# A change to a kernel

A Trainium2 kernel in raw Bass. Each change is traced through the code before it is run; then its result is given, and at the end why.

## The inputs

From the reference program:

~~~python
kernel_name = 'mk_gnn_resnorm_d4_gnn_r32_3d9787'
~~~

The reference program's inputs, by name, type and shape:

~~~text
x: float32 [3125, 32]
src: int32 [100000]
dst: int32 [100000]
edge_type_86: int32 [100000]
edge_weight: float32 [100000]
edge_weight1: float32 [100000, 1]
L0_gnn_Wq: float32 [32, 32]
L0_gnn_Wk: float32 [32, 32]
L0_gnn_Wv: float32 [32, 32]
L0_gnn_Wo: float32 [32, 32]
L1_gnn_weight: float32 [16, 32, 32]
L1_gnn_w_comp: float32 [86, 16]
L1_gnn_self_loop_weight: float32 [32, 32]
L1_gnn_A1_w: float32 [32, 32]
L1_gnn_A1_b: float32 [32]
L1_gnn_A2_w: float32 [32, 32]
L1_gnn_A2_b: float32 [32]
L1_gnn_rel_emb: float32 [86, 32]
L3_gnn_Wl: float32 [3, 32, 256]
L3_gnn_bl: float32 [3, 256]
L3_gnn_Wr: float32 [3, 32, 256]
L3_gnn_br: float32 [3, 256]
L3_gnn_att: float32 [3, 8, 32]
L3_gnn_conv_bias: float32 [3, 32]
L3_gnn_bn_gamma: float32 [3, 32]
L3_gnn_bn_beta: float32 [3, 32]
~~~

## The kernel

This version passes the check below. Parts that the changes do not touch are left out, as marked.

~~~python
from contextlib import ExitStack
import concourse.bass as bass
from concourse import mybir
F32 = mybir.dt.float32
BF16 = mybir.dt.bfloat16
F16 = mybir.dt.float16
I32 = mybir.dt.int32
U32 = mybir.dt.uint32
ALU = mybir.AluOpType
ACT = mybir.ActivationFunctionType
AX = mybir.AxisListType
P = 128
D = 32
N, E = 3125, 100000
K = 4
GE = K * P
NB = -(-N // P)
NP = NB * P
TAIL = N - (NB - 1) * P
RING = 4
G = -(-((E + NB * (GE - 1)) // GE) // RING) * RING
SL = G * GE
RUN = SL // P
# ... lines 24 to 33 stand in the diff
W3 = H3 * D
TAB3 = W3 + D + H3
ROW3 = W3 + H3
LEAK = 0.2
PE_ADDS = 1
ACC0 = D + H0
ACC1 = NBASE * D + D
ACC3 = W3 + 2 * H3 + 1
# ... lines 42 to 47 stand in the diff
    def __call__(self, name):
        if name not in self.made:
            self.made[name] = self.nc.alloc_semaphore(name=f"{self.tag}_{name}")
        return self.made[name]
def need(eng, sem, value):
    if not isinstance(value, int) or value > 0:
        eng.wait_ge(sem, value)
def groups(eng, body, turns=G // RING):
    for i in range(2):
        for u in range(RING):
            body(i, u)
    with eng.Fori(2, turns, 1) as i:
        for u in range(RING):
            body(i, u)
class Mem:
    pass
def allocate(nc, ctx):
    m = Mem()
    def sb(name, shape, dt=F32):
        t = ctx.enter_context(nc.sbuf_tensor(name, shape, dt))
        return t
    m.ident = sb("ident", [P, P])
    m.ident_b = sb("ident_b", [P, P], BF16)
    m.iota_b = sb("iota_b", [P, P], BF16)
    m.iota_row = sb("iota_row", [P, P])
    m.ones = sb("ones", [P, P])
    m.upper = sb("upper", [NB, NB])
    m.src_i = sb("src_i", [P, G + 2 * RING, K], I32)
# ... lines 76 to 82 left out
    m.X = sb("X", [P, NB, D])
    m.Y = sb("Y", [P, NB, D])
    m.Z = sb("Z", [P, NB, D])
    m.XT = sb("XT", [D + 1, NP])
    rows = sb("rows", [P, max(NB * ROW3, G * K * H3)])
    m.rows = rows
    m.probs = rows[:, 0:G * K * H3]
    m.R = rows[:, 0:NB * ROW3].rearrange("p (b w) -> p b w", b=NB)
    m.Rr = rows[:, 0:NB * D].rearrange("p (b w) -> p b w", b=NB)
    at = NB * D
    m.type_in = rows[:, at:at + RING * K * TYPE_W].rearrange("p (n k w) -> p n k w", n=RING, k=K)
    at += RING * K * TYPE_W
# ... lines 95 to 112 stand in the diff
    m.work = sb("work", [P, 2, K * ACC1])
    m.red = sb("red", [P, 2, K * H3])
    m.lin = sb("lin", [P, 2, K * H3])
    m.lg = sb("lg", [P, RING, K * H3])
    m.xl = sb("xl", [P, RING, K, D])
    m.a1 = sb("a1", [P, 2, 4, K])
# ... lines 119 to 131 stand in the diff
    m.small = sb("small", [P, 5, NB, H3])
    m.line = sb("line", [P, 4, NB])
    m.c8 = sb("c8", [P, 6, H3])
    m.r8 = sb("r8", [H3, 4, P])
    m.bnv = sb("bnv", [P, 4, D])
# ... lines 137 to 147 left out
    m.w1b = sb("w1b", [P, 4, D])
    m.w1s = sb("w1s", [D, D])
    m.relt = sb("relt", [NREL, D + NBASE])
    m.col = sb("col", [P, 8])
# ... lines 152 to 160 stand in the diff
    m.first_d = dram("first_d", [SL])
# ... lines 162 to 168 stand in the diff
    m.prob_d = {n: dram(f"prob_{n}", [SL, h]) for n, h in soft}
    m.max_d = {n: dram(f"max_{n}", [SL, h]) for n, h in soft}
    return m
def edge_counts(m):
    b = m.big
    dst_i, dst_f = b[0:EP, 0:EF].bitcast(I32), b[0:EP, EF:2 * EF]
    below = [b[0:EP, (2 + n) * EF:(3 + n) * EF] for n in range(2)]
    return dst_i, dst_f, below, b[0:EP, 4 * EF:4 * EF + NB + 1]
def constants(nc, m, a):
    with ExitStack() as ctx:
        s = Stage(nc, "const")
        block = ctx.enter_context(nc.Block())
# ... lines 181 to 207 left out
        def _(dve):
            nc.vector.memset(m.X[:, NB - 1, :], 0.0).then_inc(s("xzero"), 1)
            nc.vector.memset(m.ones[:, :], 1.0).then_inc(s("ones"), 1)
# ... lines 211 to 215 left out
            dve.wait_ge(s("dst"), 16)
            dst_i, dst_f, below, counts = edge_counts(m)
            nc.vector.tensor_copy(dst_f, dst_i).then_inc(s("dst_f"), 1)
            dve.wait_ge(s("dst_f"), 1)
# ... lines 220 to 252 left out
        def _(pe):
            pe.wait_ge(s("ones"), 1)
            pe.wait_ge(s("brow"), 3)
            nc.tensor.matmul(m.psC[:, 0, 0:3 * D], m.ones[0:1, :], m.brow[:, :, W3:W3 + D], start=True, stop=True
                             ).then_inc(s("spread"), 1)
# ... lines 258 to 275 left out
        def _(sp):
            sp.dma_start(edge_counts(m)[0], a["dst"][0:E].rearrange("(p f) -> p f", p=EP)).then_inc(s("dst"), 16)
            sp.wait_ge(s("xzero"), 1)
            for n, (dst, src) in enumerate(LOADS):
                sp.dma_start(dst, src, allow_slow_non_contiguous=True).then_inc(s("loads"), 16)
            sp.wait_ge(s("loads"), 16 * len(LOADS))
def cut(nc, m, a):
    b = m.big
    counts = edge_counts(m)[3]
    at = 4 * EF + 32
# ... lines 286 to 292 left out
    def slots(n, w=1):
# ... lines 294 to 297 left out
    first, nxt, t1, ng, g0, g1, off, num = (col[0:NB, n:n + 1] for n in range(8))
# ... lines 299 to 301 left out
        block = ctx.enter_context(nc.Block())
# ... lines 303 to 317 left out
            def step(ins):
                n[0] += 1
                ins.then_inc(s("v"), 1)
                dve.wait_ge(s("v"), n[0])
# ... lines 322 to 343 left out
            dve.sem_inc(s("masks"), 1)
# ... lines 345 to 361 left out
            dve.sem_inc(s("keys"), 1)
        @block.gpsimd
        def _(pool):
            nc.gpsimd.iota(g_no, [[1, G]], base=0, channel_multiplier=0, allow_small_or_imprecise_dtypes=True)
            nc.gpsimd.iota(num, [[0, 1]], base=0, channel_multiplier=1,
                           allow_small_or_imprecise_dtypes=True).then_inc(s("iota"), 1)
            loads(pool, "pool")
# ... lines 369 to 374 left out
            nc.tensor.matmul(m.psC[0:NB, 0, 2:3], m.upper[:, :], ng, start=True, stop=True).then_inc(s("sums"), 1)
# ... lines 376 to 378 left out
            nc.tensor.matmul(m.psC[:, 1, 0:G], bcol, mask, start=True, stop=True).then_inc(s("sums"), 1)
        @block.sync
        def _(sp):
            loads(sp, "sp")
            sp.wait_ge(s("keys"), 1)
            sp.dma_start(m.key_d[1:SL + 1].rearrange("(g p k) -> p g k", p=P, k=K), slot_f).then_inc(s("out"), 16)
            sp.dma_start(m.key_d[0:1].rearrange("(a k) -> a k", a=1), m.guard[:, :]).then_inc(s("out"), 16)
            sp.dma_start(m.key_d[SL + 1:SL + 2].rearrange("(a k) -> a k", a=1), m.guard[:, :]).then_inc(s("out"), 16)
            sp.wait_ge(s("out"), 48)
        @block.scalar
        def _(act):
            loads(act, "act")
# ... lines 391 to 393 left out
        block = ctx.enter_context(nc.Block())
# ... lines 395 to 406 left out
        def _(dve):
            dve.wait_ge(s("keys"), 48)
            nc.vector.tensor_tensor(f1, own, prev, ALU.not_equal)
            nc.vector.tensor_tensor(f2, own, nxt_k, ALU.not_equal).then_inc(s("flags"), 1)
            dve.wait_ge(s("flags"), 1)
            nc.vector.tensor_scalar(m.new_seg[:, :], f1, -BIG, None, ALU.mult)
            nc.vector.tensor_scalar(m.end_seg[:, :], f2, -BIG, None, ALU.mult)
def tables(nc, m, name, sources, dests, tab, side, layer=None):
# ... lines 415 to 417 left out
    rows = sources.shape[0]
    steps = [range(b, min(b + 4, NB)) for b in range(0, NB, 4)]
    parts = 4
    ends = [(n + 1) * NB // parts for n in range(parts)]
    def bank(b, n):
        return m.psA[:, b % 2, n * 512:n * 512 + (sources, dests)[n].shape[1]]
    with ExitStack() as ctx:
        s = Stage(nc, f"tab_{name}")
        block = ctx.enter_context(nc.Block())
        @block.tensor
        def _(pe):
            def turn(n):
                need(pe, s("copied"), n - 1)
                for b in steps[n]:
                    at = (b - steps[n][0]) * P
                    ins = nc.tensor.transpose(m.psT[0:D, n % 2, at:at + P], m.X[:, b, :], m.ident[:, :])
                ins.then_inc(s("turned"), 1)
# ... lines 435 to 444 left out
        def _(act):
            def copy_turned(n):
                bs = steps[n]
# ... lines 448 to 451 left out
            for b in range(NB):
# ... lines 453 to 455 left out
                tab(out[:, b, :], bank(b, 0)).then_inc(s("tab"), 1)
                if gat:
                    act.wait_ge(s("made_side"), b + 1)
                    side(b, bank(b, 1)).then_inc(s("side"), 1)
        @block.vector
        def _(dve):
            if w > W3 or name == "r":
                lo = W3 + H3 if w > W3 else 0
                nc.vector.tensor_copy(out[:, :, lo:lo + D], m.X[:, :, :]).then_inc(s("x"), 1)
# ... lines 465 to 468 left out
            for b in range(0 if gat else NB):
                dve.wait_ge(s("made_side"), b + 1)
                side(b, bank(b, 1)).then_inc(s("side"), 1)
        @block.sync
        def _(sp):
            view = m.table_d[name].rearrange("(b p) w -> p b w", p=P)
            sp.wait_ge(s("x"), 1)
            for lo, hi in zip([0] + ends, ends):
                sp.wait_ge(s("tab"), hi)
                sp.dma_start(view[:, lo:hi, :], out[:, lo:hi, :]).then_inc(s("out"), 16)
            sp.wait_ge(s("out"), 16 * parts)
def normalised(nc, m, tag, addends):
    with ExitStack() as ctx:
        s = Stage(nc, f"ln_{tag}")
        block = ctx.enter_context(nc.Block())
        mean, var = m.line[:, 0, :], m.line[:, 1, :]
        wide = [P, NB, D]
        @block.vector
        def _(dve):
            n = [0]
            def step(ins):
                n[0] += 1
                ins.then_inc(s("v"), 1)
                dve.wait_ge(s("v"), n[0])
            total = addends[0]
            for t in addends[1:]:
                step(nc.vector.tensor_tensor(m.Z[:, :, :], total[:, :, :], t[:, :, :], ALU.add))
                total = m.Z
# ... lines 497 to 500 left out
            step(nc.vector.tensor_tensor(m.X[:, :, :], m.Z[:, :, :], m.Z[:, :, :], ALU.mult))
            step(nc.vector.tensor_reduce(var, m.X[:, :, :], AX.X, ALU.add))
            dve.sem_inc(s("var"), 1)
            dve.wait_ge(s("root"), 1)
            step(nc.vector.reciprocal(var, var))
            nc.vector.tensor_tensor(m.X[:, :, :], m.Z[:, :, :], var.unsqueeze(2).to_broadcast(wide), ALU.mult)
        @block.scalar
# ... lines 508 to 517 stand in the diff
            g = i * RING + u
            if u == 1:
                for v in range(RING):
                    need(pool, s(f"rows{v}"), 16 * K * i)
                indices(i + 1, 1 - odd)
            need(pool, used, g - RING + 1)
            if stored:
# ... lines 525 to 527 left out
            for k in range(K):
                pool.indirect_dma_start(m.gx[:, u, k, 0:w], None, table,
                                        bass.IndirectOffsetOnAxis(
                                            m.gi[:, odd, u * K + k:u * K + k + 1].bitcast(U32), 0)
                                        ).then_inc(s(f"rows{u}"), 16)
    turns = tiles // (K * RING)
# ... lines 534 to 540 left out
def one_hot(nc, m, g, slot, half_width=False):
    to, pattern = (m.oh_b, m.iota_b) if half_width else (m.oh, m.iota_row)
# ... lines 543 to 548 left out
def add_up(nc, m, dve, g, w, ps, s, blk=None):
    if blk is None:
        blk = block_of(m, dve, g)
    dve.wait_ge(s("added"), g + 1)
# ... lines 553 to 558 left out
def logits(nc, m, name, heads, cols, layer):
# ... lines 560 to 562 left out
    at = w - D
# ... lines 564 to 569 left out
    with ExitStack() as ctx:
        s = Stage(nc, f"log_{name}")
        block = ctx.enter_context(nc.Block())
        @block.gpsimd
        def _(pool):
            gather(nc, m, s, pool, m.table_d[name], w, s("read"), True)
        @block.vector
        def _(dve):
# ... lines 578 to 598 left out
            def products(g, slot):
                half = slot % 2
                apart, whole = K - PE_ADDS, K
# ... lines 602 to 658 left out
            def turn(g, half):
                act.wait_ge(s("turned"), g + 1)
                need(act, s("projected"), g - 1)
                nc.scalar.copy(m.ohT[:, half, :], turned_b(half)).then_inc(s("ohT"), 1)
# ... lines 663 to 752 left out
            def store(i, u):
                g = i * RING + u
                sp.wait_ge(s("logits"), g + 1)
                sp.dma_start(lview[bass.ds(g, 1)].rearrange("a p w -> (a p) w"), m.lg[:, u, 0:K * heads]
                             ).then_inc(s(f"lg{u}"), 16)
# ... lines 758 to 778 left out
    wide = RUN * heads
# ... lines 780 to 789 left out
        block = ctx.enter_context(nc.Block())
# ... lines 791 to 802 left out
            def step(ins):
                n[0] += 1
                ins.then_inc(s("v"), 1)
                dve.wait_ge(s("v"), n[0])
# ... lines 807 to 848 left out
        def _(act):
            for c in range(PARTS):
                act.wait_ge(s("shifted"), c + 1)
                nc.scalar.activation(cut(L, c), cut(L, c), ACT.Exp).then_inc(s("exp"), 1)
# ... lines 853 to 857 left out
                nc.tensor.transpose(m.psT[0:heads, 0, P:2 * P], flag, m.ident[:, :]).then_inc(s("rows"), 1)
                pe.wait_ge(s("carries"), back + 1)
                nc.tensor.transpose(m.psT[:, 1, 0:heads], carry_r, m.ident[0:heads, 0:heads]).then_inc(s("cols"), 1)
def weighted_sums(nc, m, name, heads, acc_w):
    gat = name != "t"
    cols = heads * D if gat else D
    extras = 3 if gat else 1
    parts, turns = 4, G // RING
    ends = (turns // 10, turns // 3, 2 * turns // 3, turns)
# ... lines 867 to 875 left out
        block = ctx.enter_context(nc.Block())
        def in_parts(eng, body, load_part=None):
# ... lines 878 to 893 left out
            def body(i, u):
                g = i * RING + u
                need(sp, s("added"), g - RING + 1)
                sp.dma_start(m.xl[:, u, :, :].rearrange("p k d -> p (k d)"),
                             xview[bass.ds(g, 1)].rearrange("a p w -> (a p) w")).then_inc(s(f"in{u}"), 16)
# ... lines 899 to 906 left out
        def _(pool):
            nc.gpsimd.memset(m.big[:, 0:NB * acc_w], 0.0).then_inc(s("acc"), 1)
# ... lines 909 to 966 left out
    msg = acc[:, :, 0:D].rearrange("p b (h c) -> p b h c", h=H0)
# ... lines 968 to 971 left out
        block = ctx.enter_context(nc.Block())
# ... lines 973 to 984 left out
        def _(act):
            for n, bs in enumerate(steps):
                act.wait_ge(s("turned"), n + 1)
                nc.scalar.copy(m.XT[0:D, bs[0] * P:(bs[-1] + 1) * P], m.psT[0:D, n % 2, 0:len(bs) * P]
                               ).then_inc(s("copied"), 1)
# ... lines 990 to 1003 left out
def relation_walk(nc, m):
# ... lines 1005 to 1009 left out
    turned = m.psT[:, 0, 0:K * P // 2].bitcast(BF16)
    with ExitStack() as ctx:
        s = Stage(nc, "rel")
        block = ctx.enter_context(nc.Block())
        @block.gpsimd
        def _(pool):
            gather(nc, m, s, pool, m.table_d[name], 2 * D, s("rhs"))
        @block.sync
        def _(sp):
            view = m.type_d.rearrange("(g p k) w -> g p (k w)", p=P, k=K)
            def body(i, u):
                g = i * RING + u
                need(sp, s("ac"), g - RING + 1)
                sp.dma_start(m.type_in[:, u, :, :].rearrange("p k w -> p (k w)"),
                             view[bass.ds(g, 1)].rearrange("a p w -> (a p) w")).then_inc(s(f"types{u}"), 16)
            groups(sp, body)
# ... lines 1026 to 1094 left out
            def turn(g, half):
                act.wait_ge(s("turned"), g + 1)
                need(act, s("fetched"), g - 1)
                nc.scalar.copy(m.ohT[:, half, :], turned).then_inc(s("ohT"), 1)
# ... lines 1099 to 1104 left out
            def body(i, u, last=False):
                g = i * RING + u
                narrow(g + 2, (u + 2) % RING)
                turn(g + 2, u % 2)
                if not last:
                    tanh(g + 1, (u + 1) % 2)
# ... lines 1111 to 1118 left out
        def _(pe):
            def turn(g, slot):
# ... lines 1121 to 1126 left out
            def add(g, slot):
# ... lines 1128 to 1137 left out
            def fetch(g, half):
# ... lines 1139 to 1141 left out
                rows = m.Rr[:, bass.ds(blk, 1), :].rearrange("p a c -> p (a c)")
                for k in range(K):
                    ins = nc.tensor.matmul(m.psC[:, half, k * D:(k + 1) * D], m.ohT[:, half, k * P:(k + 1) * P],
                                           rows, start=True, stop=True)
                ins.then_inc(s("fetched"), 1)
            def body(i, u):
                g = i * RING + u
                fetch(g + 1, (u + 1) % 2)
                turn(g + 2, (u + 2) % RING)
                add(g, u)
# ... lines 1152 to 1155 left out
def relational_out(nc, m):
    acc = m.big[:, 0:NB * ACC1].rearrange("p (b w) -> p b w", b=NB)
    nq = NBASE * D // P
    with ExitStack() as ctx:
        s = Stage(nc, "out_r")
        block = ctx.enter_context(nc.Block())
        @block.tensor
        def _(pe):
            def turn(b):
# ... lines 1165 to 1168 left out
                nc.tensor.transpose(m.psA[0:D, b % 2, 512:512 + P], acc[:, b, NBASE * D:ACC1], m.ident[:, :]
                                    ).then_inc(s("turned"), 1)
            turn(0)
            for b in range(NB):
                if b + 1 < NB:
                    turn(b + 1)
                pe.wait_ge(s("copied"), 2 * (b + 1))
# ... lines 1176 to 1180 left out
                nc.tensor.matmul(m.psC[:, b % 2, 0:D], zt[0:D, 512:512 + P], m.w1s[:, :], start=False, stop=True
                                 ).then_inc(s("made"), 1)
        @block.scalar
        def _(act):
            for b in range(NB):
                act.wait_ge(s("turned"), b + 1)
                need(act, s("made"), b - 1)
                zt = m.work[:, b % 2, :]
                nc.scalar.copy(zt[:, 0:512], m.psA[:, b % 2, 0:512]).then_inc(s("copied"), 1)
                nc.scalar.copy(zt[0:D, 512:512 + P], m.psA[0:D, b % 2, 512:512 + P]).then_inc(s("copied"), 1)
        @block.vector
        def _(dve):
            for b in range(NB):
                dve.wait_ge(s("made"), b + 1)
                nc.vector.tensor_scalar(m.Y[:, b, :], m.psC[:, b % 2, 0:D], 0.0, None, ALU.max).then_inc(s("y"), 1)
def relational(nc, m):
    def side(b, ps):
        return nc.vector.tensor_copy(m.Rr[:, b, :], ps)
    tables(nc, m, "r", m.w1[:, 0:D], m.w1[:, D:2 * D], lambda o, ps: nc.scalar.copy(o[:, D:2 * D], ps), side)
# ... lines 1200 to 1351 stand in the diff
    steps = [range(b, min(b + 4, NB)) for b in range(0, NB, 4)]
    def part(n):
        return m.work[:, n % 2, 0:len(steps[n]) * W3].rearrange("p (b w) -> p b w", w=W3)
    def reduce(n):
        bs = steps[n]
        dve.wait_ge(s("self_summed"), n + 1)
        nc.vector.scalar_tensor_tensor(out=part(n), in0=part(n), scalar=LEAK, in1=part(n), op0=ALU.mult,
                                       op1=ALU.max).then_inc(s("self_leaky"), 1)
        dve.wait_ge(s("self_leaky"), n + 1)
        nc.vector.tensor_tensor(part(n), part(n), m.att3[:, l, :].unsqueeze(1)
                                .to_broadcast([P, len(bs), W3]), ALU.mult).then_inc(s("self_weighted"), 1)
# ... lines 1363 to 1366 left out
    for n, bs in enumerate(steps):
        dve.wait_ge(s("tab"), bs[-1] + 1)
        dve.wait_ge(s("side"), bs[-1] + 1)
# ... lines 1370 to 1375 left out
def attention_out(nc, m, l):
    acc = m.big[:, 0:NB * ACC3].rearrange("p (b w) -> p b w", b=NB)
    sums = acc[:, :, 0:W3].rearrange("p b (h c) -> p b h c", h=H3)
    own = m.big[:, NB * ACC3:NB * (ACC3 + W3)].rearrange("p (b h c) -> p b h c", b=NB, h=H3)
    den, top, flag = acc[:, :, W3:W3 + H3], acc[:, :, W3 + H3:W3 + 2 * H3], acc[:, :, ACC3 - 1:ACC3]
    most, e_self, e_edge, total, none = (m.small[:, n, :, :] for n in range(5))
    pairs = [range(b, min(b + 2, NB)) for b in range(0, NB, 2)]
    ends = (6, 12, 18, NB)
    with ExitStack() as ctx:
        s = Stage(nc, f"out_g{l}")
        block = ctx.enter_context(nc.Block())
        @block.vector
        def _(dve):
            n = [0]
            def step(ins):
                n[0] += 1
                ins.then_inc(s("v"), 1)
                dve.wait_ge(s("v"), n[0])
# ... lines 1394 to 1406 left out
            for lo, hi in zip((0,) + ends, ends):
                wide = [P, hi - lo, H3, D]
                part, self_part = sums[:, lo:hi], own[:, lo:hi]
# ... lines 1410 to 1412 left out
                nc.vector.tensor_tensor(part, part, self_part, ALU.add).then_inc(s("sums"), 1)
        @block.scalar
        def _(act):
            def copy_out(n):
                bs = pairs[n]
# ... lines 1418 to 1432 left out
        def _(pe):
            def turn(n):
# ... lines 1435 to 1456 left out
    wide = [P, NB, D]
    with ExitStack() as ctx:
        s = Stage(nc, f"bn{tag}")
        block = ctx.enter_context(nc.Block())
# ... lines 1461 to 1465 left out
            def step(ins):
                n[0] += 1
                ins.then_inc(s("v"), 1)
                dve.wait_ge(s("v"), n[0])
# ... lines 1470 to 1490 left out
        def _(pe):
            for n in range(2):
                pe.wait_ge(s("ready"), n + 1)
                nc.tensor.matmul(m.psC[:, n, 0:D], m.ones[:, :], m.sum_in[:, :], start=True, stop=True
                                 ).then_inc(s("sums"), 1)
        @block.scalar
        def _(act):
            act.wait_ge(s("sums"), 2)
            nc.scalar.activation(var, m.psC[:, 1, 0:D], ACT.Sqrt, bias=m.eps[:, 0:1], scale=1.0 / N
                                 ).then_inc(s("root"), 1)
def attention(nc, m):
    with ExitStack() as ctx:
        block = ctx.enter_context(nc.Block())
        @block.vector
        def _(dve):
            nc.vector.tensor_copy(m.Y[:, :, :], m.X[:, :, :])
# ... lines 1507 to 1544 left out
        block = ctx.enter_context(nc.Block())
        @block.sync
        def _(sp):
            sp.dma_start(out[0:(NB - 1) * P, :].rearrange("(b p) d -> p b d", p=P), m.X[:, 0:NB - 1, :]
                         ).then_inc(s("out"), 16)
            sp.dma_start(out[(NB - 1) * P:N, :], m.X[0:TAIL, NB - 1, :]).then_inc(s("out"), 16)
            sp.wait_ge(s("out"), 32)
# ... lines 1552 to 1574 left out
~~~

## The check

Each version is built for the chip and then run in the instruction-level simulator with its race detector on. The run must end, and the outputs must be finite and agree with the reference within bounds. A version can fail by a data race, a semaphore race, a deadlock, NaN or inf, wrong values, a read of memory that it has not written, or a refusal by the build. The simulator fills memory that was never written with NaN and refuses most reads of bytes that still belong to an earlier tile.

## Change 1, to the kernel above

~~~diff
--- before.py
+++ after.py
@@ -24,10 +24,14 @@
 EP = 125
 EF = E // EP
 NREL, NBASE = 86, 16
-Q = 4
-QUADS = -(-N // Q)
-QP = NP // Q
-TILES = -(-E // (P * K * RING)) * K * RING
+WIN = 8
+LOS = P // WIN
+HIS = -(-N // LOS)
+NWIN = 392
+WP = NWIN // 4
+TC, TP = 7, 112
+VISITS = 1176
+DENSE_AT = 5 * TC * P
 TYPE_W = D + NBASE
 H0 = 4
 H3 = 8
@@ -42,6 +46,7 @@
 BIG = 1e30
 LN_EPS = 1e-5
 assert EP * EF == E and RUN * P == SL and EF == RUN - 80
+assert TC * TP * P >= E and NWIN * WIN > N and VISITS >= TC * TP + NWIN - 1 and VISITS % (3 * RING) == 0
 class Stage:
     def __init__(self, nc, tag):
         self.nc, self.tag, self.made = nc, tag, {}
@@ -95,18 +100,16 @@
     m.node_b = rows[:, at:at + K * P].bitcast(BF16).rearrange("p (n k q) -> p n k q", n=2, k=K)
     m.big = sb("big", [P, 2 * RUN * H3])
     m.maxima = m.big[:, NB * ACC3:NB * ACC3 + G * K * H3]
-    m.cols_hot = m.big[:, 0:K * QP].bitcast(BF16).rearrange("p (n k c) -> p n k c", n=2, k=K)
-    at = K * QP
-    m.quad_w = m.big[:, at:at + TILES * Q].rearrange("p (t q) -> p t q", q=Q)
-    at += TILES * Q
-    m.dst_i = m.big[:, at:at + TILES + 2 * RING * K].bitcast(I32)
-    at += TILES + 2 * RING * K
-    m.src_col = m.big[:, at:at + TILES]
-    at += TILES
-    m.tile_tmp = m.big[:, at:at + 4 * TILES].rearrange("p (n t) -> p n t", n=4)
-    m.gx = sb("gx", [P, RING, K, TAB3])
+    at = DENSE_AT + 4 * VISITS
+    m.v_key, m.v_hi, m.v_w, m.win_no = (m.big[:, at + n * VISITS:at + (n + 1) * VISITS] for n in range(4))
+    m.gx_all = sb("gx", [P, RING * K * TAB3])
+    m.gx = m.gx_all[:, :].rearrange("p (n k w) -> p n k w", n=RING, k=K)
+    m.v_keep = m.gx_all[:, 2 * VISITS:3 * VISITS]
+    m.hi_no = m.gx_all[:, 3 * VISITS:3 * VISITS + HIS]
+    m.v_home = m.gx_all[0:1, VISITS:2 * VISITS].bitcast(I32)
     m.gi = sb("gi", [P, 2, RING * K], I32)
     one_hots = sb("oh", [P, RING * K * P])
+    m.one_hots = one_hots
     m.oh = one_hots[:, :].rearrange("p (n k q) -> p n k q", n=RING, k=K)
     m.oh_b = one_hots[:, 0:RING * K * P // 2].bitcast(BF16).rearrange("p (n k q) -> p n k q", n=RING, k=K)
     m.ohT = sb("ohT", [P, 2, K * P])
@@ -119,13 +122,6 @@
     m.typ = m.work[:, :, 512:512 + K * NREL // 2].bitcast(BF16).rearrange("p n (k r) -> p n k r", k=K)
     m.typT = m.work[0:NREL, :, 1024:1024 + K * P]
     m.type_out = m.work[:, :, 1536:1536 + K * TYPE_W]
-    m.zeros = m.ohT[:, 0, :]
-    m.iota_h = m.ohT[:, 1, 0:QP // 2].bitcast(F16)
-    wide = K * Q * D
-    m.msg = m.work[:, :, 0:wide]
-    m.rest = m.work[:, :, wide:2 * wide]
-    m.parts = m.work[:, :, 2 * wide:2 * wide + 3 * wide // 2].bitcast(BF16).rearrange(
-        "p n (j w) -> p n j w", j=3)
     m.ac = sb("ac", [P, 2, K, NBASE])
     m.lx = sb("lx", [P, 2, K, D])
     m.self3 = sb("self3", [P, NB, H3])
@@ -152,9 +148,10 @@
     m.coli = sb("coli", [P, 1], I32)
     m.eps = sb("eps", [P, 1])
     m.guard = sb("guard", [1, 1])
-    m.psA = ctx.enter_context(nc.psum_tensor("psA", [P, 2, 1024], F32))
-    m.psT = ctx.enter_context(nc.psum_tensor("psT", [P, 2, 512], F32))
-    m.psC = ctx.enter_context(nc.psum_tensor("psC", [P, 2, 512], F32))
+    m.ps = ctx.enter_context(nc.psum_tensor("ps", [P, 8, 512], F32))
+    m.psA = m.ps[:, 0:4, :].rearrange("p (n h) w -> p n (h w)", n=2)
+    m.psT = m.ps[:, 4:6, :]
+    m.psC = m.ps[:, 6:8, :]
     def dram(name, shape):
         return nc.dram_tensor(name, shape, F32, kind="Internal").ap()
     m.key_d = dram("key_d", [SL + 2])
@@ -162,7 +159,8 @@
     m.last_d = dram("last_d", [SL])
     m.type_d = dram("type_d", [SL, TYPE_W])
     m.table_d = {n: dram(f"table_{n}", [NP, w]) for n, w in
-                 (("t", 2 * D), ("r", 2 * D), ("s0", D), ("s1", D), ("s2", D), ("s3", D), ("g0", TAB3), ("g1", TAB3), ("g2", TAB3))}
+                 (("t", 2 * D), ("r", 2 * D), ("g0", TAB3), ("g1", TAB3), ("g2", TAB3))}
+    m.dense_d = dram("dense_d", [(NWIN + RING) * P, HIS])
     soft = (("t", H0), ("g0", H3), ("g1", H3), ("g2", H3))
     m.xs_d = {n: dram(f"xs_{n}", [SL, D]) for n, _ in soft}
     m.logit_d = {n: dram(f"logit_{n}", [SL, h]) for n, h in soft}
@@ -508,10 +506,9 @@
         def _(act):
             act.wait_ge(s("var"), 1)
             nc.scalar.activation(var, var, ACT.Sqrt, bias=m.eps[:, 0:1], scale=1.0 / D).then_inc(s("root"), 1)
-def gather(nc, m, s, pool, table, w, used, stored=False, index=None, tiles=G * K):
+def gather(nc, m, s, pool, table, w, used, stored=False, tiles=G * K):
     def indices(i, odd):
-        at = m.src_i[:, bass.ds(i * RING, RING), :].rearrange("p g k -> p (g k)") if index is None else \
-            index[:, bass.ds(i * RING * K, RING * K)]
+        at = m.src_i[:, bass.ds(i * RING, RING), :].rearrange("p g k -> p (g k)")
         nc.gpsimd.tensor_copy(m.gi[:, odd, :], at).then_inc(s("indices"), 1)
     def turn(i, odd):
         for u in range(RING):
@@ -1200,152 +1197,281 @@
     relation_walk(nc, m)
     relational_out(nc, m)
     normalised(nc, m, "r", (m.X, m.Y))
-def edge_tiles(nc, m, a):
-    src_i, w_e = m.tile_tmp[:, 0, :].bitcast(I32), m.tile_tmp[:, 1, :]
-    low_i, low = m.tile_tmp[:, 2, :].bitcast(I32), m.tile_tmp[:, 3, :]
-    iota = m.work[:, 0, 0:QP]
-    with ExitStack() as ctx:
-        s = Stage(nc, "tiles")
+def dense_plan(nc, m, a):
+    dst_i, src_i, w_t = (m.big[0:TP, n * TC * P:(n + 1) * TC * P].rearrange("p (c f) -> p c f", c=TC) for n in range(3))
+    dst_i, src_i = dst_i.bitcast(I32), src_i.bitcast(I32)
+    key_t, hi_t = (m.big[0:TP, n * TC * P:(n + 1) * TC * P].rearrange("p (c f) -> p c f", c=TC) for n in (3, 4))
+    at = DENSE_AT
+    spare = m.big[:, at:at + 4 * VISITS]
+    masks = spare[0:WP, :].rearrange("p (j v) -> p j v", j=4)
+    full = spare[0:TP, 0:TC * NWIN].rearrange("p (c w) -> p c w", c=TC)
+    picks = [spare[0:TP, c * VISITS:(c + 1) * VISITS] if c < 4 else
+             m.rows[0:TP, (c - 4) * VISITS:(c - 3) * VISITS] for c in range(TC)]
+    dst_f = m.work[0:TP, 0, 0:TC * P].rearrange("p (c f) -> p c f", c=TC)
+    lo_f = m.work[0:TP, 0, TC * P:2 * TC * P].rearrange("p (c f) -> p c f", c=TC)
+    visit_no, win_no = m.work[:, 1, 0:VISITS], m.win_no
+    tile_of = m.rows[:, 3 * VISITS:4 * VISITS]
+    win_at = m.rows[:, 4 * VISITS:4 * VISITS + NWIN]
+    win_col, first_col = m.rows[0:WP, 5 * VISITS:5 * VISITS + 4], m.rows[0:WP, 5 * VISITS + 4:5 * VISITS + 8]
+    tile_col = m.rows[0:TP, 5 * VISITS + 8:5 * VISITS + 8 + TC]
+    spill, home = m.XT[0:1, 0:VISITS], m.gx[0:1, 0, :, :].rearrange("p k w -> p (k w)")[:, 0:VISITS]
+    def third(n):
+        return slice(n * VISITS // 3, (n + 1) * VISITS // 3)
+    def bank(n):
+        return m.ps[:, n, 0:VISITS // 3]
+    with ExitStack() as ctx:
+        s = Stage(nc, "plan")
         block = ctx.enter_context(nc.Block())
         @block.sync
         def _(sp):
-            for dst, name in ((src_i, "src"), (m.dst_i[:, 0:TILES], "dst"), (w_e, "edge_weight")):
-                sp.dma_start(dst, a[name][0:P * TILES].rearrange("(p t) -> p t", p=P)).then_inc(s("in"), 16)
-            sp.dma_start(m.table_d["s0"].rearrange("(b p) d -> p b d", p=P), m.X[:, :, :]).then_inc(s("out"), 16)
-            sp.wait_ge(s("in"), 48)
-            sp.wait_ge(s("out"), 16)
+            for t, name in ((dst_i, "dst"), (src_i, "src"), (w_t, "edge_weight")):
+                sp.dma_start(t, a[name][0:TP * TC * P].rearrange("(c p f) -> p c f", p=TP, f=P)).then_inc(s(name), 16)
         @block.gpsimd
         def _(pool):
-            nc.gpsimd.iota(iota, [[1, QP]], base=0, channel_multiplier=0,
-                           allow_small_or_imprecise_dtypes=True).then_inc(s("iota"), 1)
+            def count(t, pattern, base=0, channel_multiplier=0):
+                return nc.gpsimd.iota(t, pattern, base=base, channel_multiplier=channel_multiplier,
+                                      allow_small_or_imprecise_dtypes=True)
+            count(win_at, [[WIN, NWIN]])
+            count(win_col, [[WP, 4]], 0, 1)
+            count(tile_col, [[TP, TC]], 0, 1)
+            count(visit_no, [[1, VISITS]])
+            count(m.hi_no[:, :], [[1, HIS]])
+            count(spill.rearrange("p (v n) -> p v n", n=RING), [[0, VISITS // RING], [1, RING]], NWIN
+                  ).then_inc(s("counts"), 1)
         @block.vector
         def _(dve):
-            nc.vector.memset(m.dst_i[:, TILES:TILES + 2 * RING * K], 0)
-            nc.vector.memset(m.zeros[:, :], 0.0)
-            dve.wait_ge(s("iota"), 1)
-            nc.vector.tensor_copy(m.iota_h[:, :], iota)
-            dve.wait_ge(s("in"), 48)
-            nc.vector.tensor_scalar(m.dst_i[:, 0:TILES], m.dst_i[:, 0:TILES], N - 1, None, ALU.min)
-            nc.vector.tensor_scalar(low_i, src_i, Q - 1, None, ALU.bitwise_and).then_inc(s("v"), 1)
-            nc.vector.tensor_scalar(src_i, src_i, Q.bit_length() - 1, None, ALU.arith_shift_right
-                                    ).then_inc(s("v"), 1)
-            dve.wait_ge(s("v"), 2)
-            nc.vector.tensor_copy(low, low_i).then_inc(s("v"), 1)
-            nc.vector.tensor_copy(m.src_col[:, :], src_i)
-            dve.wait_ge(s("v"), 3)
-            for q in range(Q):
-                nc.vector.scalar_tensor_tensor(out=m.quad_w[:, :, q], in0=low, scalar=float(q), in1=w_e,
-                                               op0=ALU.is_equal, op1=ALU.mult)
-def smoothing_walk(nc, m, n):
-    name = f"s{n}"
-    turns = TILES // (K * RING)
-    cols = ((0, 512), (512, QP))
-    chunks = -(-QP // P)
-    whole = QP // P
-    out = m.work[:, 0, 0:chunks * P].rearrange("p (c w) -> p c w", w=P)
-    with ExitStack() as ctx:
-        s = Stage(nc, f"smooth_{name}")
+            n = [0]
+            def step(ins):
+                n[0] += 1
+                ins.then_inc(s("v"), 1)
+                dve.wait_ge(s("v"), n[0])
+            dve.wait_ge(s("dst"), 16)
+            step(nc.vector.tensor_copy(dst_f, dst_i))
+            dve.wait_ge(s("counts"), 1)
+            for c in range(TC):
+                ins = nc.vector.tensor_scalar(full[:, c, :], win_at[0:TP, :], dst_f[:, c, P - 1:P], None, ALU.is_gt)
+            ins.then_inc(s("full"), 1)
+            dve.wait_ge(s("src"), 16)
+            step(nc.vector.tensor_scalar(dst_i, src_i, LOS - 1, None, ALU.bitwise_and))
+            nc.vector.tensor_scalar(src_i, src_i, LOS.bit_length() - 1, None, ALU.arith_shift_right)
+            step(nc.vector.tensor_copy(lo_f, dst_i))
+            nc.vector.scalar_tensor_tensor(out=key_t, in0=dst_f, scalar=float(LOS), in1=lo_f, op0=ALU.mult, op1=ALU.add)
+            nc.vector.tensor_copy(hi_t, src_i).then_inc(s("keys"), 1)
+            dve.wait_ge(s("firsts"), 1)
+            step(nc.vector.tensor_tensor(first_col, m.ps[0:WP, 3, 0:4], win_col, ALU.add))
+            for j in range(4):
+                ins = nc.vector.tensor_scalar(masks[:, j, :], visit_no[0:WP, :], first_col[:, j:j + 1], None, ALU.is_ge)
+            ins.then_inc(s("masks"), 1)
+            dve.wait_ge(s("wins"), 1)
+            for k in range(3):
+                ins = nc.vector.tensor_scalar(win_no[:, third(k)], bank(k), -1.0, None, ALU.add)
+            step(ins)
+            step(nc.vector.tensor_tensor(tile_of, visit_no, win_no, ALU.subtract))
+            for c in range(TC):
+                ins = nc.vector.tensor_scalar(picks[c], tile_of[0:TP, :], tile_col[:, c:c + 1], None, ALU.is_equal)
+            ins.then_inc(s("picks"), 1)
+            nc.vector.memset(m.v_keep[:, 0:1], 0.0)
+            step(nc.vector.tensor_tensor(m.v_keep[:, 1:VISITS], win_no[:, 1:VISITS], win_no[:, 0:VISITS - 1], ALU.is_equal))
+            step(nc.vector.tensor_tensor(spill, spill, win_no[0:1, :], ALU.subtract))
+            nc.vector.tensor_copy(home[:, VISITS - 1:VISITS], win_no[0:1, VISITS - 1:VISITS])
+            step(nc.vector.tensor_tensor(spill[:, 0:VISITS - 1], spill[:, 0:VISITS - 1], m.v_keep[0:1, 1:VISITS], ALU.mult))
+            step(nc.vector.tensor_tensor(home[:, 0:VISITS - 1], spill[:, 0:VISITS - 1], win_no[0:1, 0:VISITS - 1], ALU.add))
+            nc.vector.tensor_copy(m.v_home[:, :], home)
+            dve.wait_ge(s("picked"), 1)
+            for k in range(3):
+                nc.vector.scalar_tensor_tensor(out=m.v_key[:, third(k)], in0=win_no[:, third(k)], scalar=-float(P),
+                                               in1=bank(3 + k), op0=ALU.mult, op1=ALU.add).then_inc(s("v_keys"), 1)
+        @block.scalar
+        def _(act):
+            act.wait_ge(s("picked"), 2)
+            for k in range(2):
+                nc.scalar.copy(m.v_hi[:, third(k)], bank(6 + k))
+            act.wait_ge(s("picked"), 3)
+            nc.scalar.copy(m.v_hi[:, third(2)], bank(0))
+            for k in range(3):
+                nc.scalar.copy(m.v_w[:, third(k)], bank((1, 2, 3)[k])).then_inc(s("copied"), 1)
+        @block.tensor
+        def _(pe):
+            pe.wait_ge(s("full"), 1)
+            for j in range(4):
+                for c in range(TC):
+                    ins = nc.tensor.matmul(m.ps[0:WP, 3, j:j + 1], full[:, c, j * WP:(j + 1) * WP], m.ones[0:TP, 0:1],
+                                           start=(c == 0), stop=(c == TC - 1))
+            ins.then_inc(s("firsts"), 1)
+            pe.wait_ge(s("masks"), 1)
+            for k in range(3):
+                for j in range(4):
+                    ins = nc.tensor.matmul(bank(k), m.ones[0:WP, :], masks[:, j, third(k)], start=(j == 0), stop=(j == 3))
+            ins.then_inc(s("wins"), 1)
+            def pick(t, k, to):
+                for c in range(TC):
+                    ins = nc.tensor.matmul(to, t[:, c, :], picks[c][:, third(k)], start=(c == 0), stop=(c == TC - 1))
+                return ins
+            pe.wait_ge(s("keys"), 1)
+            pe.wait_ge(s("picks"), 1)
+            for k in range(3):
+                ins = pick(key_t, k, bank(3 + k))
+            ins.then_inc(s("picked"), 1)
+            for k in range(2):
+                ins = pick(hi_t, k, bank(6 + k))
+            ins.then_inc(s("picked"), 1)
+            pick(hi_t, 2, bank(0))
+            pe.wait_ge(s("edge_weight"), 16)
+            pick(w_t, 0, bank(1))
+            ins = pick(w_t, 1, bank(2))
+            pe.wait_ge(s("v_keys"), 1)
+            pick(w_t, 2, bank(3)).then_inc(s("picked"), 1)
+def dense_fill(nc, m):
+    spots = m.one_hots[:, 0:RING * P].rearrange("p (n q) -> p n q", n=RING)
+    at = RING * P
+    his = m.one_hots[:, at:at + RING * HIS].rearrange("p (n h) -> p n h", n=RING)
+    sums = m.big[:, 0:RING * HIS].rearrange("p (n h) -> p n h", n=RING)
+    turns = VISITS // RING
+    def before(u):
+        return (u + RING - 1) % RING
+    with ExitStack() as ctx:
+        s = Stage(nc, "fill")
         block = ctx.enter_context(nc.Block())
-        @block.gpsimd
-        def _(pool):
-            gather(nc, m, s, pool, m.table_d[name], D, s("message"), index=m.dst_i, tiles=TILES)
         @block.vector
         def _(dve):
-            def column_hots(g, half, ks):
-                for k in ks:
-                    ins = nc.vector.tensor_scalar(m.cols_hot[:, half, k, 0:QUADS], m.iota_h[:, 0:QUADS],
-                                                  m.src_col[:, bass.ds(g * K + k, 1)], None, ALU.is_equal)
-                return ins
+            def add(i, u):
+                v = i * RING + u
+                dve.wait_ge(s("made"), v + 1)
+                need(dve, s("summed"), v)
+                need(dve, s(f"stored{u}"), 16 * i)
+                nc.vector.scalar_tensor_tensor(out=sums[:, u, :], in0=sums[:, before(u), :],
+                                               scalar=m.v_keep[:, bass.ds(v, 1)], in1=m.ps[:, u, 0:HIS],
+                                               op0=ALU.mult, op1=ALU.add).then_inc(s("summed"), 1)
             def body(i, u):
-                g = i * RING + u
-                half = u % 2
-                dve.wait_ge(s(f"rows{u}"), 16 * K * (i + 1))
-                need(dve, s("low"), g - 1)
-                shape = [P, K, Q, D]
-                nc.vector.tensor_tensor(m.msg[:, half, :].rearrange("p (k q d) -> p k q d", k=K, q=Q),
-                                        m.quad_w[:, bass.ds(g * K, K), :].unsqueeze(3).to_broadcast(shape),
-                                        m.gx[:, u, :, 0:D].unsqueeze(2).to_broadcast(shape), ALU.mult
-                                        ).then_inc(s("message"), 1)
-                need(dve, s("added"), g - 1)
-                column_hots(g, half, range(K // 2))
-                dve.wait_ge(s("high"), g + 1)
-                dve.wait_ge(s("message"), g + 1)
-                nc.vector.tensor_tensor(m.rest[:, half, :], m.msg[:, half, :], m.parts[:, half, 0, :], ALU.subtract
-                                        ).then_inc(s("rest"), 1)
-                column_hots(g, half, range(K // 2, K)).then_inc(s("col_hot"), 1)
-                dve.wait_ge(s("middle"), g + 1)
-                dve.wait_ge(s("rest"), g + 1)
-                nc.vector.tensor_tensor(m.parts[:, half, 2, :], m.rest[:, half, :], m.parts[:, half, 1, :],
-                                        ALU.subtract).then_inc(s("low"), 1)
+                v = i * RING + u
+                need(dve, s("made"), v - RING + 1)
+                nc.vector.tensor_scalar(spots[:, u, :], m.iota_row[:, :], m.v_key[:, bass.ds(v, 1)],
+                                        m.v_w[:, bass.ds(v, 1)], ALU.is_equal, ALU.mult)
+                nc.vector.tensor_scalar(his[:, u, :], m.hi_no[:, :], m.v_hi[:, bass.ds(v, 1)], None, ALU.is_equal
+                                        ).then_inc(s("hot"), 1)
+                if u:
+                    add(i, u - 1)
+                elif not isinstance(i, int) or i:
+                    add(i - 1, RING - 1)
+            nc.vector.memset(sums[:, RING - 1, :], 0.0)
             groups(dve, body, turns)
-            dve.wait_ge(s("total"), 1)
-            nc.vector.tensor_copy(m.big[:, 0:QP], m.psA[:, 0, 0:QP]).then_inc(s("sums"), 1)
-            for bank in range(2):
-                dve.wait_ge(s("turned"), bank + 1)
-                c0, c1 = (0, 4) if bank == 0 else (4, whole)
-                ins = nc.vector.tensor_copy(out[:, c0:c1, :].rearrange("p c w -> p (c w)"),
-                                            m.psT[:, bank, 0:(c1 - c0) * P])
-                if bank and chunks > whole:
-                    ins = nc.vector.tensor_copy(out[0:QP - whole * P, whole, :],
-                                                m.psT[0:QP - whole * P, bank, (whole - 4) * P:(chunks - 4) * P])
-                ins.then_inc(s("out"), 1)
+            add(turns - 1, RING - 1)
+        @block.tensor
+        def _(pe):
+            def body(i, u):
+                v = i * RING + u
+                pe.wait_ge(s("hot"), v + 1)
+                need(pe, s("summed"), v - RING + 1)
+                nc.tensor.matmul(m.ps[:, u, 0:HIS], spots[:, u, :], his[:, u, :], start=True, stop=True
+                                 ).then_inc(s("made"), 1)
+            groups(pe, body, turns)
+        def store(eng, slots):
+            def body(i, u):
+                if u not in slots:
+                    return
+                v = i * RING + u
+                home = eng.value_load(m.v_home[0:1, bass.ds(v, 1)], min_val=0, max_val=NWIN + RING - 1)
+                eng.wait_ge(s("summed"), v + 1)
+                eng.dma_start(m.dense_d.rearrange("(w p) h -> w p h", p=P)[bass.ds(home, 1)].rearrange("a p h -> (a p) h"),
+                              sums[:, u, :]).then_inc(s(f"stored{u}"), 16)
+            groups(eng, body, turns)
+            for u in slots:
+                eng.wait_ge(s(f"stored{u}"), 16 * turns)
+        @block.sync
+        def _(sp):
+            store(sp, (0, 2))
         @block.scalar
         def _(act):
-            def body(i, u):
-                g = i * RING + u
-                half = u % 2
-                need(act, s("added"), g - 1)
-                act.wait_ge(s("message"), g + 1)
-                nc.scalar.copy(m.parts[:, half, 0, :], m.msg[:, half, :]).then_inc(s("high"), 1)
-                act.wait_ge(s("rest"), g + 1)
-                nc.scalar.copy(m.parts[:, half, 1, :], m.rest[:, half, :]).then_inc(s("middle"), 1)
-            groups(act, body, turns)
-        @block.tensor
-        def _(pe):
-            for lo, hi in cols:
-                nc.tensor.matmul(m.psA[:, 0, lo:hi], m.zeros[:, 0:P], m.zeros[:, 0:hi - lo], start=True, stop=False)
-            def body(i, u):
-                g = i * RING + u
-                half = u % 2
-                for part in ("col_hot", "high", "middle", "low"):
-                    pe.wait_ge(s(part), g + 1)
-                for k in range(K):
-                    for j in range(3):
-                        for lo, hi in ((0, 512), (512, QUADS)):
-                            ins = nc.tensor.matmul(m.psA[:, 0, lo:hi], m.parts[:, half, j, k * P:(k + 1) * P],
-                                                   m.cols_hot[:, half, k, lo:hi], start=False, stop=False)
-                ins.then_inc(s("added"), 1)
-            groups(pe, body, turns)
-            for lo, hi in cols:
-                ins = nc.tensor.matmul(m.psA[:, 0, lo:hi], m.zeros[:, 0:P], m.zeros[:, 0:hi - lo], start=False,
-                                       stop=True)
-            ins.then_inc(s("total"), 1)
-            pe.wait_ge(s("sums"), 1)
-            for c in range(chunks):
-                width = min(P, QP - c * P)
-                ins = nc.tensor.transpose(m.psT[0:width, c // 4, (c % 4) * P:(c % 4 + 1) * P],
-                                          m.big[:, c * P:c * P + width], m.ident[:, :])
-                if c in (3, chunks - 1):
-                    ins.then_inc(s("turned"), 1)
-        @block.sync
-        def _(sp):
-            rows = m.table_d[f"s{n + 1}"].rearrange("(r q) d -> r (q d)", q=Q)
-            sp.wait_ge(s("out"), 2)
-            sp.dma_start(rows[0:whole * P].rearrange("(c p) w -> p c w", p=P), out[:, 0:whole, :]
-                         ).then_inc(s("stored"), 16)
-            sp.dma_start(rows[whole * P:QP], out[0:QP - whole * P, whole, :]).then_inc(s("stored"), 16)
-            sp.wait_ge(s("stored"), 32)
-def smoothing(nc, m, a):
-    edge_tiles(nc, m, a)
-    for n in range(3):
-        smoothing_walk(nc, m, n)
-    with ExitStack() as ctx:
-        s = Stage(nc, "smoothed")
+            store(act, (1, 3))
+def dense_layers(nc, m):
+    wide = LOS * HIS // 2
+    part = wide // 4
+    AHEAD = 3
+    areas = [m.big[:, 0:4 * wide], m.big[:, 4 * wide:8 * wide], m.rows[:, 0:4 * wide]]
+    areas = [t.rearrange("p (j w) -> p j w", j=4) for t in areas]
+    turned = m.gx_all[:, 0:2 * wide]
+    by_lo = turned.rearrange("p (h l) -> p l h", l=LOS)
+    los = LOS // 8
+    stored = m.dense_d.rearrange("(d l) h -> d (l h)", l=LOS)
+    rounds = [range(b, min(b + 4, NB)) for b in range(0, NB, 4)]
+    fold = m.work[:, 0, 0:D]
+    chain = (m.X, m.Y, m.Z, m.Y)
+    near = 16
+    def turn(n, h, q):
+        return (2 * n + h) * len(rounds) + q
+    with ExitStack() as ctx:
+        s = Stage(nc, "dense")
         block = ctx.enter_context(nc.Block())
         @block.sync
         def _(sp):
-            sp.dma_start(m.Y[:, :, :], m.table_d["s3"].rearrange("(b p) d -> p b d", p=P)).then_inc(s("in"), 16)
-            sp.wait_ge(s("in"), 16)
+            for n in range(3):
+                for h in range(2):
+                    for q, bs in enumerate(rounds):
+                        r = turn(n, h, q)
+                        need(sp, s("used"), r - AHEAD + 1)
+                        for j, b in enumerate(bs):
+                            rows = min(P, N - b * P)
+                            sp.dma_start(areas[r % AHEAD][0:rows, j, :],
+                                         stored[b * P:b * P + rows, h * wide:(h + 1) * wide]
+                                         ).then_inc(s(f"in{r % AHEAD}"), 16)
+        @block.tensor
+        def _(pe):
+            landed = [0] * AHEAD
+            for n in range(3):
+                for h in range(2):
+                    for q, bs in enumerate(rounds):
+                        r = turn(n, h, q)
+                        landed[r % AHEAD] += 16 * len(bs)
+                        pe.wait_ge(s(f"in{r % AHEAD}"), landed[r % AHEAD])
+                        if n and not h and not q:
+                            pe.wait_ge(s("nodes"), n)
+                        if n and h and not q:
+                            pe.wait_ge(s("copied"), 8 * n)
+                        for k in range(4):
+                            for j, b in enumerate(bs):
+                                rows = min(P, N - b * P)
+                                ins = nc.tensor.matmul(m.ps[j * D:(j + 1) * D, 4 * h + k, 0:part], chain[n][0:rows, b, :],
+                                                       areas[r % AHEAD][0:rows, j, k * part:(k + 1) * part],
+                                                       start=(q == 0), stop=(b + 4 >= NB))
+                        ins.then_inc(s("used"), 1)
+                pe.wait_ge(s("copied"), 8 * (n + 1))
+                if not n:
+                    pe.wait_ge(s("fold"), 1)
+                for b in range(NB):
+                    last = b == NB - 1
+                    count = 2 * wide - b * P if last else P
+                    ins = nc.tensor.matmul(m.ps[0:count, b // near, (b % near) * D:(b % near + 1) * D], turned[:, b * P:b * P + count],
+                                           fold, start=True, stop=True)
+                ins.then_inc(s("folded"), 1)
+        @block.scalar
+        def _(act):
+            for n in range(3):
+                for h in range(2):
+                    act.wait_ge(s("used"), turn(n, h, len(rounds) - 1) + 1)
+                    need(act, s("folded"), n)
+                    for k in range(4):
+                        at = (4 * h + k) * los
+                        nc.scalar.copy(by_lo[:, at:at + los, :], m.ps[:, 4 * h + k, 0:part].rearrange(
+                            "p (l h) -> p l h", l=los)).then_inc(s("copied"), 1)
+        @block.vector
+        def _(dve):
+            nc.vector.tensor_reduce(fold, m.ident[:, :].rearrange("p (j d) -> p d j", j=4), AX.X, ALU.add
+                                    ).then_inc(s("fold"), 1)
+            for t in (m.Y, m.Z):
+                nc.vector.memset(t[:, NB - 1, :], 0.0)
+            edge = 2 * wide - (NB - 1) * P
+            for n in range(3):
+                dve.wait_ge(s("folded"), n + 1)
+                to = chain[n + 1]
+                nc.vector.tensor_copy(to[:, 0:near, :].rearrange("p b d -> p (b d)"), m.ps[:, 0, 0:near * D])
+                nc.vector.tensor_copy(to[:, near:NB - 1, :].rearrange("p b d -> p (b d)"),
+                                      m.ps[:, 1, 0:(NB - 1 - near) * D])
+                nc.vector.tensor_copy(to[0:edge, NB - 1, :], m.ps[0:edge, 1, (NB - 1 - near) * D:(NB - near) * D]
+                                      ).then_inc(s("nodes"), 1)
+def smoothing(nc, m, a):
+    dense_plan(nc, m, a)
+    dense_fill(nc, m)
+    dense_layers(nc, m)
     normalised(nc, m, "s", (m.X, m.Y))
 def self_logits(nc, m, s, dve, l):
     xl = m.big[:, 0:NB * TAB3].rearrange("p (b w) -> p b w", b=NB)
~~~

### Trace

1. Hunks in order.
   - Constants: Q, QUADS, QP and TILES go. WIN=8, LOS=16, HIS=196, NWIN=392, WP=98, TC=7, TP=112, VISITS=1176 and DENSE_AT=4480 arrive, with an assert.
   - `allocate`: the smoothing views of `big`, `work` and `ohT` go. v_key, v_hi, v_w, win_no sit in `big`; v_keep, hi_no, v_home in `gx_all`. One PSUM tensor `ps` is cut into psA, psT, psC.
   - DRAM: s0 to s3 go, `dense_d` arrives.
   - `gather` loses `index`.
   - edge_tiles and smoothing_walk become dense_plan, dense_fill and dense_layers, with semaphores of stages plan, fill and dense.

2. Constants. 7·112·128 = 100352, which equals the old P·TILES (128·784), so the input slices keep their length. 392·8 = 3136 > 3125, 784+391 = 1175 ≤ 1176, and 1176 % 12 = 0. The assert holds.

3. Space. `big` has 2·880·8 = 14080 columns. v_key begins at 4480+4704 = 9184 and win_no ends at 13888. `gx_all` has 4736 columns: home 0–1176, v_home 1176–2352, v_keep 2352–3528, hi_no 3528–3724. `rows` has 7040, and the plan's columns end at 5880+15 = 5895. `spill` is row 0 of XT, 1176 of 3200. SBUF does not grow. `ps` is 8 banks, as psA+psT+psC were, and the views keep the bank numbering.

4. Plan, arithmetic. `full` marks 8w > last dst of a tile; the matmul over TP and c gives first[w], the count of tiles wholly before window w. Adding win_col (98j+p) gives first[w]+w, the first visit of w. Window 0 starts at visit 0, and each later window starts strictly after the previous one. win_no counts starts minus one; tile_of = v − win_no. Visit 1175 may name tile 784, which has no pick: its weights are 0. Sorted dst is needed. The padded dst values are not shown; the old clamp to N−1 suggests values at or above N, which fall outside the rows read later.

5. Plan, operand order. Is src_i shifted while it is still read? `step(...bitwise_and)` waits first, and the shift is followed by `step(nc.vector.tensor_copy(lo_f, dst_i))`, which finishes later on the same in-order queue, before hi_t reads it. key_t reads dst_f and lo_f, both stepped. masks overwrite `full` only after firsts, and picks overwrite masks only after wins. Both matmul sets have then completed.

6. Plan, banks. firsts uses bank 3, wins 0–2. DVE reads 0–2 before `picks`, which PE waits for. Keys go to 3, 4, 5; hi to 6, 7 and 0; weights to 1, 2, then 3 after `pe.wait_ge(s("v_keys"), 1)`, when DVE has left bank 3. ACT copies 6 and 7 at picked 2, and 0–3 at picked 3; DVE may still be on 4 and 5. No bank has two engines at once. Can these waits circle? v_keys needs picked 1, which precedes PE's wait. No.

7. v_home. keep[v+1]=1 gives the spill row NWIN+v%4; 0 gives the window; the last column is set alone. Range 0..395 fits dense_d's 396 blocks. Every window has a last visit, so blocks 0..391 are all written. Values are small integers, exact through fp32 and int32.

8. Fill, first trips. v=0: spots and his, hot 1. v=1: hot 2, then add(0,0) waits made 1 and reads sums[3], memset earlier. That memset precedes hot 1, and made 1 follows hot 1, so the read is ordered. v=4: needs made 1 before rewriting spots[0], then add(0,3) covers v=3. In the Fori at i=2, u=0 calls add(1,3), v=7. The tail add covers 1175. Each visit is added once.

9. Fill, reuse. At v=400 (i=100, u=0): add waits made 401, summed 400 and stored0 1600, so the earlier stores of slot 0 have landed. PE waits summed 397, so bank 0's visit 396 was read. The next store of a slot is issued only after the full count of the previous one, so stored{u} never has two DMAs in flight, and the spill block of that slot has ordered writers. PE needs summed v−3, and DVE has reached v−1 after turn v. No cycle. Last: both queues wait 16·294.

10. Fill, operands. spots is (iota_row == v_key)·v_w with two fp32 pointer scalars. The sum has in0 in SBUF and only in1 in PSUM, within the one-PSUM-input limit stated by the Trainium skill's PSUM page. Result row w·128+(dst−8w)·16+lo = dst·16+lo, which is what `stored` reads.

11. Layers, loads. wide = 1568, part = 392; areas take big 0–12544 and 6272 of rows. Seven rounds, the last with block 24 alone and 53 rows. r=3 waits used 1 before refilling area 0; PE waits the whole sum `landed`, so a mix of DMAs cannot meet it early. r=41 waits used 39.

12. Layers, accumulation. Four groups are open in one bank, at partitions 32j. Does one start clear another? The Trainium skill's PSUM page makes the zero region bank × written quadrants, and each output fills one quadrant. j=0 starts at b=0 and stops at b=24; j=1..3 stop at 21..23, since b+4 ≥ 25. Start partition 96 with 32 columns is a legal column tile in the TensorE page. All row starts are 0, so no two row tiles share a bank.

13. Layers, hand-offs. ACT copies banks 0–3 after used 7 while PE writes 4–7. The fold waits copied 8, writes banks 0 and 1 (16·32 = 512 columns), last block 64 rows. DVE reads after folded; PE's next h=0 waits nodes. ACT rewrites `turned` only after folded n. by_lo turns columns l·196+h into src = 16h+l. fold[p,d] is 1 where p%32 = d. The chain X, Y, Z, Y computes out[src] = Σ w·x[dst], the old direction, leaving X intact.

14. One loose pair: the memset of Y block 24 and the first copy into Y[0:64, 24] are same-engine writes with no semaphore, folded depending only on `fold`, issued earlier. The VectorE page says the next op does not start until the pipe empties (its warning concerns reading after writing), and two other instructions precede that copy. The removed code also overwrote src_i right after a DVE read without a wait. The pair does not look like a race.

15. Weighing. No fault was found. The riskiest new access is the indexed store to dense_d, closed by `need(dve, s(f"stored{u}"), 16 * i)`; next are the quadrant-stacked groups, closed by the zero region. Residual doubt rests on unseen input padding and on the memset order. The forecast is a pass.

Verdict before the run: it passes the check (chance of passing: 82 in 100).

### Result

The version failed with a data race.

~~~text
RaceCondition: Single-core race (core 0)
WRITE(Y) without proper synchronization with prior op WRITE(Y) which is DVE instruction #7138, but this WRITE is only synchronized with DVE instructions through #7137.
Prior Instruction I-8825 : DVE Memset out=[dt.float32@Y_set+768:[[800, 128], [1, 32]]] mode=Const constant=0 
Current Instruction I-8830 : DVE TensorCopy out=[dt.float32@Y_set+768:[[800, 64], [1, 32]]] in=[dt.float32@ps_set+768:[[4096, 64], [1, 32]]]  update:S[dense_nodes]++1
~~~

## Trying a fix

Step 14 names the pair and wrongly clears it. The message's prior op, I-8825, is the zeroing of `Y` block 24, DVE #7138; the current op, I-8830, is the copy into `to[0:edge, NB - 1, :]` at n = 0, on 64 partitions of the same bytes. Its ordering comes from `folded`, through PE's wait on `fold`. That count is raised only by the `tensor_reduce`, evidently #7137, before the memsets. Issue order completes nothing, so `nc.vector.memset(t[:, NB - 1, :], 0.0)` set it off. A repair can make completed memsets part of that chain. Counting both in `fold` does so without a new semaphore. `Z` is already ordered: `nodes` 1, PE and `folded` 2 precede its copy.

~~~diff
--- before.py
+++ after.py
@@ -1437,5 +1437,5 @@
                 pe.wait_ge(s("copied"), 8 * (n + 1))
                 if not n:
-                    pe.wait_ge(s("fold"), 1)
+                    pe.wait_ge(s("fold"), 3)
                 for b in range(NB):
                     last = b == NB - 1
@@ -1459,5 +1459,5 @@
                                     ).then_inc(s("fold"), 1)
             for t in (m.Y, m.Z):
-                nc.vector.memset(t[:, NB - 1, :], 0.0)
+                nc.vector.memset(t[:, NB - 1, :], 0.0).then_inc(s("fold"), 1)
             edge = 2 * wide - (NB - 1) * P
             for n in range(3):
~~~

The reduction and two memsets raise `fold` to exactly 3, and none of them waits for PE, so no cycle arises. PE's `folded` then follows both memsets, and the copy waits for `folded`. No semaphore or space is added. Later writes to `Z` and `Y` follow `nodes` through PE. What remains is a fault hidden behind this one, in the later layers or in the values from the unseen padding; a pass is more likely. Chance of passing: 85 in 100.

The patched version passed the check.

The run confirms that the copy into `Y` is ordered once the chain behind `folded` includes the memsets; the patched version was not run on a chip. The patch cures the fault. It orders slightly more than the fault needs: PE's first fold also waits for the memset of `Z`, which `nodes` already ordered before the copy into `Z`. Both memsets placed before the `tensor_reduce` would likely serve as well, but no run tested that.

## Why change 1 failed

The message applies the check's deciding rule: two writes of the same bytes by VectorE instructions need a wait or an explicit drain between them, and program order alone is not enough. Before the change one DMA filled the whole of `m.Y` at the end of the smoothing, so no zeroing was overwritten there.

On a chip harm is unlikely, though not run. The Z memset and two copies lie between, and the Trainium skill's VectorE page measured that one intervening op removes a stale read.

The trace in hindsight. Step 14 found the right pair and even the reason, "`folded` depending only on `fold`, issued earlier", then closed it with "does not look like a race". It assumed that the engine's order of writes satisfies the check. It took half a statement from the VectorE page: the same section adds that a next op that is not held starts earlier and that the gap is no data-visibility fence. Its support from the removed code was a write of `src_i` after a read, a different hazard from two writes, so it proved nothing.

Following increments would have shown it: in the failing version no DVE increment stands between the memsets and the first copies. Step 8 did this correctly for the `sums` memset, where `hot` comes after it. Step 15's "No fault was found" falls with step 14.

To carry over. When a change initialises part of a buffer on VectorE and VectorE later overwrites it, check that an explicit drain stands between the two, or that the wait before the second write descends from an increment on the first write itself or on a later compute instruction of that engine. An increment raised just before the initialisation does not cover it.
